# Values scratch layout, expert store shape, combine-phase row-number staging and vector-queue order in the recurrent attention/MoE kernel

A Trainium2 kernel in raw Bass, reviewed for correctness before it was run.

## The reference

~~~python
import numpy as np
import jax
import jax.numpy as jnp
def _softmax(x, axis=-1):
    return jax.nn.softmax(x, axis=axis)
def _gelu(x):
    return jax.nn.gelu(x, approximate=True)
def _silu(x):
    return jax.nn.silu(x)
def _sigmoid(x):
    return jax.nn.sigmoid(x)
def _layernorm(x, axis=-1, eps=1e-05):
    m = jnp.mean(x, axis=axis, keepdims=True)
    v = jnp.var(x, axis=axis, keepdims=True)
    return (x - m) / jnp.sqrt(v + eps)
def _scatter_add(tgt, idx, src, axis=0):
    return tgt.at[idx].add(src)
def _segment_sum(src, seg, n):
    return jax.ops.segment_sum(src, seg, n)
kernel_name = 'mk_recurrent_d1_jaxref_r4_1a93d0'
def setup_inputs(seed: int=0):
    np.random.seed(seed)
    _w = jnp.asarray
    def _L0_attn_setup():
        import jax, jax.numpy as jnp
        import numpy as np
        B, S, D = (2, 512, 256)
        H, DH = (16, 64)
        DQL, DKVL = (128, 128)
        DR = 64
        TOPK = 64
        LN_EPS = 1e-05
        ROPE_BASE = 10000.0
        def _rope_tables(seq_len, dim):
            inv_freq = 1.0 / ROPE_BASE ** (np.arange(0, dim, 2, dtype=np.float32) / dim)
            t = np.arange(seq_len, dtype=np.float32)
            freqs = np.outer(t, inv_freq)
            cos = np.concatenate([np.cos(freqs), np.cos(freqs)], -1)[:, ::2]
            sin = np.concatenate([np.sin(freqs), np.sin(freqs)], -1)[:, ::2]
            return (jnp.asarray(cos), jnp.asarray(sin))
        def _apply_rope_subspace(x, d_rope):
            s = x.shape[-2]
            cos, sin = _rope_tables(s, d_rope)
            xr, xp = (x[..., :d_rope], x[..., d_rope:])
            e, o = (xr[..., 0::2], xr[..., 1::2])
            rot = jnp.stack([e * cos - o * sin, e * sin + o * cos], axis=-1).reshape(xr.shape)
            return jnp.concatenate([rot, xp], axis=-1)
        def _reference_tuple_inner(x, w_down_q, w_down_kv, w_up_q, w_up_k, w_up_v, w_out, ln_scale, ln_bias):
            b, s, d = x.shape
            residual = x
            mu = jnp.mean(x, axis=-1, keepdims=True)
            var = jnp.mean((x - mu) ** 2, axis=-1, keepdims=True)
            h = (x - mu) * jax.lax.rsqrt(var + LN_EPS) * ln_scale + ln_bias
            c_q = h @ w_down_q.T
            c_kv = h @ w_down_kv.T
            q = (c_q @ w_up_q.T).reshape(b, s, H, DH).transpose(0, 2, 1, 3)
            k = (c_kv @ w_up_k.T).reshape(b, s, H, DH).transpose(0, 2, 1, 3)
            v = (c_kv @ w_up_v.T).reshape(b, s, H, DH).transpose(0, 2, 1, 3)
            q = _apply_rope_subspace(q, DR)
            k = _apply_rope_subspace(k, DR)
            scale = 1.0 / np.sqrt(DH).astype(np.float32)
            scores = jnp.einsum('bhqd,bhkd->bhqk', q, k) * scale
            _, indices = jax.lax.top_k(scores, min(TOPK, s))
            attn = jax.nn.softmax(scores, axis=-1)
            out = jnp.einsum('bhqk,bhkd->bhqd', attn, v)
            out = out.transpose(0, 2, 1, 3).reshape(b, s, H * DH)
            out = out @ w_out.T + residual
            return (out, indices.astype(jnp.int64))
        key = jax.random.key(seed)
        ks = jax.random.split(key, 7)
        init = lambda k, shape: jax.random.normal(k, shape, jnp.float32) * 0.02
        return {'x': jax.random.normal(ks[0], (B, S, D), jnp.float32), 'w_down_q': init(ks[1], (DQL, D)), 'w_down_kv': init(ks[2], (DKVL, D)), 'w_up_q': init(ks[3], (H * DH, DQL)), 'w_up_k': init(ks[4], (H * DH, DKVL)), 'w_up_v': init(ks[5], (H * DH, DKVL)), 'w_out': init(ks[6], (D, H * DH)), 'ln_scale': jnp.ones((D,), jnp.float32), 'ln_bias': jnp.zeros((D,), jnp.float32)}
    _L0_attn_in = _L0_attn_setup()
    def _L0_ffn_setup():
        import jax, jax.numpy as jnp
        import numpy as np
        NUM_EXPERTS = 8
        TOP_K = 2
        CAP_RATIO = 1.25
        INIT_STD = 0.02
        key = jax.random.key(seed)
        k1, k2, k3, k4 = jax.random.split(key, 4)
        B, T, H, F = (4, 512, 256, 1024)
        x = jax.random.normal(k1, (B, T, H), jnp.float32)
        router_w = jax.random.normal(k2, (NUM_EXPERTS, H), jnp.float32) * INIT_STD
        w1 = jax.random.normal(k3, (NUM_EXPERTS, H, F), jnp.float32) * INIT_STD
        w2 = jax.random.normal(k4, (NUM_EXPERTS, F, H), jnp.float32) * INIT_STD
        return {'x': x, 'router_w': router_w, 'w1': w1, 'w2': w2}
    _L0_ffn_in = _L0_ffn_setup()
    _d = {'L0_attn_x': _L0_attn_in['x'], 'L0_attn_w_down_q': _L0_attn_in['w_down_q'], 'L0_attn_w_down_kv': _L0_attn_in['w_down_kv'], 'L0_attn_w_up_q': _L0_attn_in['w_up_q'], 'L0_attn_w_up_k': _L0_attn_in['w_up_k'], 'L0_attn_w_up_v': _L0_attn_in['w_up_v'], 'L0_attn_w_out': _L0_attn_in['w_out'], 'L0_attn_ln_scale': _L0_attn_in['ln_scale'], 'L0_attn_ln_bias': _L0_attn_in['ln_bias'], 'L0_ffn_router_w': _L0_ffn_in['router_w'], 'L0_ffn_w1': _L0_ffn_in['w1'], 'L0_ffn_w2': _L0_ffn_in['w2']}
    _x0 = _d['L0_attn_x']
    _d['L0_attn_x'] = jax.random.normal(jax.random.fold_in(jax.random.key(seed), 1), (8, 1024, 256), dtype=_x0.dtype)
    del _x0
    return _d
def reference(L0_attn_x, L0_attn_w_down_q, L0_attn_w_down_kv, L0_attn_w_up_q, L0_attn_w_up_k, L0_attn_w_up_v, L0_attn_w_out, L0_attn_ln_scale, L0_attn_ln_bias, L0_ffn_router_w, L0_ffn_w1, L0_ffn_w2):
    def _L0_attn_ref(x, w_down_q, w_down_kv, w_up_q, w_up_k, w_up_v, w_out, ln_scale, ln_bias):
        import jax, jax.numpy as jnp
        import numpy as np
        B, S, D = (2, 512, 256)
        H, DH = (16, 64)
        DQL, DKVL = (128, 128)
        DR = 64
        TOPK = 64
        LN_EPS = 1e-05
        ROPE_BASE = 10000.0
        def _rope_tables(seq_len, dim):
            inv_freq = 1.0 / ROPE_BASE ** (np.arange(0, dim, 2, dtype=np.float32) / dim)
            t = np.arange(seq_len, dtype=np.float32)
            freqs = np.outer(t, inv_freq)
            cos = np.concatenate([np.cos(freqs), np.cos(freqs)], -1)[:, ::2]
            sin = np.concatenate([np.sin(freqs), np.sin(freqs)], -1)[:, ::2]
            return (jnp.asarray(cos), jnp.asarray(sin))
        def _apply_rope_subspace(x, d_rope):
            s = x.shape[-2]
            cos, sin = _rope_tables(s, d_rope)
            xr, xp = (x[..., :d_rope], x[..., d_rope:])
            e, o = (xr[..., 0::2], xr[..., 1::2])
            rot = jnp.stack([e * cos - o * sin, e * sin + o * cos], axis=-1).reshape(xr.shape)
            return jnp.concatenate([rot, xp], axis=-1)
        def _reference_tuple_inner(x, w_down_q, w_down_kv, w_up_q, w_up_k, w_up_v, w_out, ln_scale, ln_bias):
            b, s, d = x.shape
            residual = x
            mu = jnp.mean(x, axis=-1, keepdims=True)
            var = jnp.mean((x - mu) ** 2, axis=-1, keepdims=True)
            h = (x - mu) * jax.lax.rsqrt(var + LN_EPS) * ln_scale + ln_bias
            c_q = h @ w_down_q.T
            c_kv = h @ w_down_kv.T
            q = (c_q @ w_up_q.T).reshape(b, s, H, DH).transpose(0, 2, 1, 3)
            k = (c_kv @ w_up_k.T).reshape(b, s, H, DH).transpose(0, 2, 1, 3)
            v = (c_kv @ w_up_v.T).reshape(b, s, H, DH).transpose(0, 2, 1, 3)
            q = _apply_rope_subspace(q, DR)
            k = _apply_rope_subspace(k, DR)
            scale = 1.0 / np.sqrt(DH).astype(np.float32)
            scores = jnp.einsum('bhqd,bhkd->bhqk', q, k) * scale
            _, indices = jax.lax.top_k(scores, min(TOPK, s))
            attn = jax.nn.softmax(scores, axis=-1)
            out = jnp.einsum('bhqk,bhkd->bhqd', attn, v)
            out = out.transpose(0, 2, 1, 3).reshape(b, s, H * DH)
            out = out @ w_out.T + residual
            return (out, indices.astype(jnp.int64))
        return _reference_tuple_inner(x, w_down_q, w_down_kv, w_up_q, w_up_k, w_up_v, w_out, ln_scale, ln_bias)[0]
    def _L0_ffn_ref(x, router_w, w1, w2):
        import jax, jax.numpy as jnp
        import numpy as np
        NUM_EXPERTS = 8
        TOP_K = 2
        CAP_RATIO = 1.25
        INIT_STD = 0.02
        B, T, H = x.shape
        E, K = (NUM_EXPERTS, TOP_K)
        xf = x.reshape(-1, H)
        N = xf.shape[0]
        P = N * K
        capacity = int(CAP_RATio * N * K / E) + 1 if False else int(CAP_RATIO * N * K / E) + 1
        logits = xf @ router_w.T
        probs = jax.nn.softmax(logits, axis=-1)
        k_probs, k_idx = jax.lax.top_k(probs, K)
        k_probs = k_probs / jnp.sum(k_probs, axis=-1, keepdims=True)
        flat_e = k_idx.reshape(-1)
        onehot = jax.nn.one_hot(flat_e, E, dtype=jnp.int32)
        rank = jnp.take_along_axis(jnp.cumsum(onehot, axis=0) - 1, flat_e[:, None], axis=1)[:, 0]
        keep = rank < capacity
        slot = jnp.minimum(rank, capacity - 1)
        token_id = jnp.arange(P) // K
        dispatched = jnp.where(keep[:, None], xf[token_id], 0.0)
        buf = jnp.zeros((E, capacity, H), x.dtype).at[flat_e, slot].add(dispatched)
        h = jax.nn.silu(jnp.einsum('ech,ehf->ecf', buf, w1))
        out_buf = jnp.einsum('ecf,efh->ech', h, w2)
        pair_out = out_buf[flat_e, slot] * keep[:, None].astype(x.dtype)
        combined = jnp.sum(pair_out.reshape(N, K, H) * k_probs[..., None], axis=1)
        return combined.reshape(B, T, H) + x
    x = L0_attn_x
    xn = _layernorm(x, axis=-1)
    s = _L0_attn_ref(xn, L0_attn_w_down_q, L0_attn_w_down_kv, L0_attn_w_up_q, L0_attn_w_up_k, L0_attn_w_up_v, L0_attn_w_out, L0_attn_ln_scale, L0_attn_ln_bias)
    g = _silu(_L0_ffn_ref(xn, L0_ffn_router_w, L0_ffn_w1, L0_ffn_w2))
    x = x + s * g
    return x
_drawn_inputs = setup_inputs
def setup_inputs(seed=0):
    import zlib
    import numpy as np
    out = dict(_drawn_inputs(seed))
    spreads = {'L0_attn_ln_scale': (1.0, 0.6), 'L0_attn_ln_bias': (0.0, 0.8)}
    factors = {'L0_attn_w_down_q': 8.0,
     'L0_attn_w_down_kv': 8.0,
     'L0_attn_w_up_q': 8.0,
     'L0_attn_w_up_k': 8.0,
     'L0_attn_w_up_v': 8.0,
     'L0_attn_w_out': 8.0}
    for name, (base, spread) in spreads.items():
        noise = np.random.default_rng([zlib.crc32(name.encode()), seed]).standard_normal(out[name].shape)
        drawn = base * np.exp(spread * noise) if base else spread * noise
        out[name] = jnp.asarray(drawn.astype(out[name].dtype))
    for name, factor in factors.items():
        out[name] = (out[name] * factor).astype(out[name].dtype)
    return out
~~~

## The kernel before

This version passed the check below.

Parts that the change does not touch are left out, as marked.

~~~python
from contextlib import ExitStack
import numpy as np
import concourse.bass as bass
from concourse import mybir
F32, F32R, I32 = mybir.dt.float32, mybir.dt.float32r, mybir.dt.int32
ALU, ACT, AX = mybir.AluOpType, mybir.ActivationFunctionType, mybir.AxisListType
P = 128
NBATCH, S, D = 8, 1024, 256
H, DH, DL = 16, 64, 128
NE, FF = 8, 1024
NTOK = NBATCH * S
NT = NTOK // P
TB = S // P
KD = D // P
HALF = 512
NH2 = S // HALF
HP = H // 2
NPAIR = NBATCH * HP
KT = S // P
CAP = int(1.25 * NTOK * 2 / NE) + 1
SLOT_P = 122
SLOT_T = 21
CAPP = SLOT_P * SLOT_T
PART_T = 3
PARTS = SLOT_T // PART_T
PW = PART_T * SLOT_P
NF = FF // P
NSLOT = NE * CAPP
EPS = 1e-5
FAR = float(1 << 20)
SCALE = 1.0 / 8.0
class At:
    def __init__(self, base, off):
        self.base, self.off, self.u = base, off, off % 2
    def n(self, k=1, add=0):
        return self.base * (2 * k) + (self.off * k + add)
    def same(self, k, add=0):
        return self.base * k + ((self.off // 2) * k + add)
    def next(self, d):
        return At(self.base, self.off + d)
def wait(eng, sem, value):
# ... lines 42 to 46 left out
class Phase:
    def __init__(self, nc, ctx, tag):
        self.nc, self.ctx, self.tag = nc, ctx, tag
    def sb(self, name, shape, dt=F32):
        return self.ctx.enter_context(self.nc.sbuf_tensor(f"{self.tag}_{name}", shape, dt))
    def ps(self, name, shape):
        return self.ctx.enter_context(self.nc.psum_tensor(f"{self.tag}_{name}", shape, F32))
    def sem(self, name):
        return self.ctx.enter_context(self.nc.semaphore(f"{self.tag}_{name}"))
    def block(self):
        return self.ctx.enter_context(self.nc.Block())
def project_phase(nc, io, scr, keep):
    with ExitStack() as ctx:
# ... lines 60 to 92 left out
        NCONST = 16 * 6
        XNT, HT, CKV, CQ, V = 0, 2, 4, 5, 6
        ITEMS = V + TB
        PASSES = ((0, 0), (0, 1), (1, 0))
# ... lines 97 to 99 left out
        def _(e):
            e.dma_start(keep["ident"][:, :], io["ident"]).then_inc(s_const, 16)
            e.dma_start(rw[:, :, :], io["rwT"].rearrange("(k p) e -> p k e", p=P)).then_inc(s_const, 16)
            e.dma_start(wd[:, 0, :, :], io["wdqT"].rearrange("(k p) m -> p k m", p=P)).then_inc(s_const, 16)
# ... lines 104 to 109 left out
            for s in s_cs:
                e.sem_inc(s, 32)
            for s in s_vs:
                e.sem_inc(s, 16)
            e.wait_ge(s_pwl, 1)
            for l in range(2):
                e.dma_start(scr["w"][:, :, :, l, :].rearrange("r w d p -> d r w p"), wpt[:, l, :, :, :].bitcast(F32)).then_inc(s_pws, 16)
            with e.Fori(0, NBATCH // 2) as it:
                for u in range(2):
                    a = At(it, u)
                    e.wait_ge(s_ln, a.n(8, 4))
                    e.dma_start(scr["xn"][a.n(), :, :].rearrange("(t p) d -> p t d", p=P), xn[u][:, :, :]).then_inc(s_xs[u], 16)
                    for x, j in ((1, 1), (2, 0)):
                        wait_apart(e, s_cl, a.n(2, x + 2), s_apart_s)
                        e.dma_start(scr["c"][a.n(), j, :, :, :], cpt[u][:, j, :, :].bitcast(F32)).then_inc(s_cs[u], 16)
                    for t in range(TB):
                        e.wait_ge(s_act, emptied(a, V + t))
                        e.dma_start(scr["v"][a.n(), :, :, t, :].rearrange("r p m -> p r m"),
                                    vsb[t % 4][:, :].rearrange("p (r m) -> p r m", r=HP)).then_inc(s_vs[t % 4], 16)
            for s in s_xs:
                e.wait_ge(s, 16 * (NBATCH // 2 + 1))
            for s in s_cs:
                e.wait_ge(s, 32 * (NBATCH // 2 + 1))
            for s in s_vs:
                e.wait_ge(s, 16 * (2 * NBATCH + 1))
            e.wait_ge(s_pws, 32)
        @blk.gpsimd
        def _(e):
            def load(a):
                e.dma_start(xin[a.u][:, :, :], io["x"][a.n(), :, :].rearrange("(t p) d -> p t d", p=P)).then_inc(s_x[a.u], 16)
            def deviations(a, k):
                wait_apart(e, s_ln, a.n(8, k + 2), s_apart)
                e.tensor_scalar(veps[:, :], mv[:, :, 1], EPS, None, ALU.add).then_inc(s_eps, 1)
                wait_apart(e, s_eps, a.n(2, k // 4 + 2), s_apart)
                e.tensor_tensor(out=rstd[:, :], in0=veps[:, :], in1=minus_half[:, :], op=ALU.pow).then_inc(s_ln, 1)
            def batch(a, more):
                deviations(a, 0)
                if more:
                    wait_apart(e, s_ln, a.n(8, -4), s_apart)
                    load(a.next(1))
                deviations(a, 4)
# ... lines 151 to 159 left out
        def _(e):
            def norm_stats(src):
                for t in range(TB):
                    last = e.bn_stats(stats[:, t, :], src[:, t, :])
                last.then_inc(s_ln, 1)
            def norm_apply(a, k, src, dst):
                wait_apart(e, s_ln, a.n(8, k + 1), s_apart_v)
                for t in range(TB):
# ... lines 168 to 173 left out
            def norms(a):
                u = a.u
                e.wait_ge(s_x[u], a.same(16, 16))
                norm_stats(xin[u])
                yield
                e.wait_ge(s_xs[u], a.same(16, 16))
                norm_apply(a, 0, xin[u], xn[u])
                yield
# ... lines 182 to 185 left out
                yield
            def batch(a, following):
                for _ in range(3):
                    if following:
                        next(following)
                e.wait_ge(s_lgf, a.n(1, 1))
                e.tensor_copy(keep["logits"][:, bass.ds(a.n(TB * NE), TB * NE)], lg[:, :, :].rearrange("p t e -> p (t e)")).then_inc(s_lgd, 1)
                e.wait_ge(s_cs[a.u], a.same(32, 32))
                for x, j, item in ((1, 1, CKV), (2, 0, CQ)):
                    e.wait_ge(s_act, emptied(a, item))
# ... lines 196 to 214 left out
        def _(e):
# ... lines 216 to 221 left out
            with e.Fori(0, NBATCH // 2) as it:
                for u in range(2):
                    a = At(it, u)
                    def empty(k, dst, **affine):
                        e.wait_ge(s_pa, a.n(ITEMS, k + 1))
                        e.activation(dst, pa[k % 2][:, :], ACT.Identity, **affine).then_inc(s_act, 1)
                    for k in range(KD):
                        empty(XNT + k, xnT[:, k, :])
# ... lines 230 to 234 left out
                    for t in range(TB):
                        e.wait_ge(s_vs[t % 4], a.n(32, 16 + 16 * (t // 4)))
                        empty(V + t, vsb[t % 4][:, :])
        @blk.tensor
# ... lines 239 to 277 left out
def route_phase(nc, io, scr, keep):
    with ExitStack() as ctx:
        ph = Phase(nc, ctx, "rt")
        sb, ps, sem = ph.sb, ph.ps, ph.sem
        C = NT * NE
# ... lines 283 to 300 left out
        def _(e):
# ... lines 302 to 304 left out
            e.dma_start(tri[:, :], io["tri"]).then_inc(s_const, 16)
            e.dma_start(keep["tok"][:, :], io["tok"]).then_inc(s_const, 16)
            e.wait_ge(s_zero, 1)
            e.dma_start(scr["table"].rearrange("(p n) o -> p (n o)", p=SLOT_P), zero[:, :]).then_inc(s_const, 16)
            e.wait_ge(s_const, 96)
        @blk.gpsimd
# ... lines 311 to 317 left out
        def _(e):
            e.wait_ge(s_const, 96)
            e.wait_ge(s_oh, 1)
            e.matmul(pp[:, :], tri[:, :], both.rearrange("p t e -> p (t e)"), start=True, stop=True)
            e.matmul(pt[:, :], ones[:, :], both.rearrange("p t e -> p (t e)"), start=True, stop=True).then_inc(s_mm, 1)
        @blk.vector
        def _(e):
# ... lines 325 to 366 left out
def attend_phase(nc, io, scr, keep):
    with ExitStack() as ctx:
        ph = Phase(nc, ctx, "at")
        sb, ps, sem = ph.sb, ph.ps, ph.sem
        NG = 8
        UNITS = NH2 * KT
        NSLOT_Q = S // P
        QB = HALF // P
        rows = [slice(0, DH), slice(DH, P)]
        bank = [slice(n * HALF, (n + 1) * HALF) for n in range(NH2)]
        PASSES = ((0, 0), (0, 1), (1, 0))
# ... lines 378 to 393 left out
        NADD = KT - 2
        ADDED = (1, 1, 2, 3, 4, 4, 5, 6)
# ... lines 396 to 431 left out
        Q, K = 0, 1
# ... lines 433 to 436 left out
        def run(e, prologue, body, tail):
# ... lines 438 to 446 left out
            for n in range(NPAIR - 5, NPAIR):
                i = At(0, n)
                body(i, i.next(-1), NPAIR - 1 - n)
            tail(At(0, NPAIR - 1))
        @blk.sync
        def _(e):
            def load_w(j, x):
                e.dma_start(w[x][j.u][:, :, :].bitcast(F32), scr["w"][j.n() % HP, x, :, :, :]).then_inc(s_ld[x][j.u], 16)
            def load_c(j, x):
                e.dma_start(c[x][:, :, :].bitcast(F32), scr["c"][j.n() // HP, x, :, :, :]).then_inc(s_ld[x][j.u], 16)
            def load(j, x):
                wait_apart(e, s_pr, projected(j.next(-1), x, 1), s_apart_s)
                load_w(j, x)
                load_c(j, x)
            def load_v(j):
                wait_apart(e, s_pv, j.n(UNITS, -UNITS), s_apart_s)
                e.dma_start(v[j.u][:, :, :], scr["v"][j.n() // HP, j.n() % HP, :, :, :]).then_inc(s_ldv[j.u], 16)
            def swap_rows(j, x):
                wait_apart(e, s_rot[x], j.n(), s_apart_s)
                e.wait_ge(s_raw[x], j.n(2, 2))
                for o in range(2):
                    e.dma_start(swp[x][o:P:2, :], raw[x][1 - o:P:2, :]).then_inc(s_swp[x], 16)
            def spread(i, n):
                e.wait_ge(s_de, i.n(2, n + 1))
                for k in range(4):
                    e.dma_start(denc[n][:, k, :], den[n][32 * k:32 * k + 1, :].rearrange("o (p k) -> o p k", p=P)).then_inc(s_denc[n], 16)
            def broadcast(i, n):
                e.wait_ge(s_recc, i.n(2, n + 1))
                e.dma_start(scr["rec"][i.n(), :, bank[n]].rearrange("h (p k) -> p h k", p=P), recc[n][:, :, :]).then_inc(s_recd[n], 16)
                e.wait_ge(s_recd[n], i.n(16, 16))
                for h in range(2):
                    e.dma_start(rec[n][rows[h], :], scr["rec"][i.n(), h, bank[n]].unsqueeze(0).broadcast_to((DH, HALF))).then_inc(s_rec[n], 16)
            def store(i):
                e.wait_ge(s_ot, i.n(2, 2))
# ... lines 481 to 532 left out
        def _(e):
            def body(i, *_):
                wait_apart(e, s_scat, i.n(32, 0), s_apart)
                e.tensor_copy(fill_i[:, :], keep["fill"][:, i.n(), :])
                e.tensor_copy(tok_i[:, :], keep["tok"][:, bass.ds(i.n(), 1)]).then_inc(s_idx, 1)
                wait_apart(e, s_idx, i.n(1, 1), s_apart)
                for k in range(2):
                    e.indirect_dma_start(out=scr["table"], out_offset=bass.IndirectOffsetOnAxis(ap=fill_i[:, k:k + 1], axis=0),
                                         in_=tok_i[:, :], in_offset=None, bounds_check=NSLOT - 1, oob_is_err=False).then_inc(s_scat, 16)
            run(e, lambda: None, body, lambda i: e.wait_ge(s_scat, 32 * NPAIR))
        @blk.vector
        def _(e):
# ... lines 545 to 577 left out
            def add_keys(i, n, k):
                a, first = k // (KT // 2), k % (KT // 2) == 1
                e.wait_ge(s_exp, i.n(UNITS, KT * n + k + 1))
                acc = sums[n][a][:, :, :]
                if not first:
                    e.wait_ge(s_sum, i.n(2 * NADD, NADD * n + ADDED[k] - 1))
                elif a == 0:
                    wait(e, s_df, i.n(2, n - 1))
                e.tensor_tensor(out=acc, in0=ex[k - 1][:, :, :] if first else acc, in1=ex[k][:, :, :], op=ALU.add).then_inc(s_sum, 1)
            def add_two(i, u):
                n, k = u // KT, u % KT
# ... lines 589 to 591 left out
            def recip(i, n):
# ... lines 593 to 596 left out
                e.reciprocal(recc[n][:, :, :], dsum[n][:, :, :]).then_inc(s_recc, 1)
            def normalise(i, n):
                e.wait_ge(s_rec[n], i.n(32, 32))
                e.wait_ge(s_osb, i.n(2, n + 1))
                if n == 0:
                    e.wait_ge(s_store[i.u], i.same(16, 16))
                e.tensor_tensor(out=oT[i.u][:, bank[n]], in0=osb[n][i.u][:, :], in1=rec[n][:, :], op=ALU.mult).then_inc(s_ot, 1)
            def prologue():
# ... lines 605 to 625 left out
                for x in (Q, K):
                    low(first, x)
                    turn_cos(second, x)
                    turn_sin(second, x)
                    turn_add(second, x)
            def body(i, prev, ahead):
                one, two = i.next(1), i.next(2)
                older = prev and not (isinstance(i.n(), int) and i.n() < 2)
                more, most = ahead >= 1, ahead >= 2
                for g in range(NG):
                    if g < 3 or more:
                        maximum(*(slot_of(i, g - 1) if g else (i, 5)), 1, s_x)
                    if g == 0 and more:
                        fold(one)
                    if g == 1 and more:
                        key_steps(one)
                    if g == 3 and most:
                        turn_cos(two, Q)
                    if g == 4 and more:
                        low(one, K)
                    if g == 5 and most:
                        turn_add(two, Q)
                    if g == 6 and prev:
                        normalise(prev, 0)
                    if g == 7 and most:
                        turn_sin(two, K)
                    if g < 2 or more:
                        maximum(*slot_of(i, g), 0, s_y)
                    if g:
                        add_two(i, 2 * g - 2)
                    elif prev:
                        add_two(prev, UNITS - 2)
                    if g == 1 and more:
                        low(one, Q)
                    if g == 2 and older:
                        normalise(prev.next(-1), 1)
                    if g == 3 and prev:
                        recip(prev, 0)
                    if g == 3 and most:
                        turn_sin(two, Q)
                    if g == 5 and most:
                        turn_cos(two, K)
                    if g == 7 and most:
                        turn_add(two, K)
                    if g == 7 and prev:
                        recip(prev, 1)
            def tail(i):
                add_two(i, UNITS - 2)
                normalise(i.next(-1), 1)
                for n in range(NH2):
                    recip(i, n)
                    normalise(i, n)
            run(e, prologue, body, tail)
        @blk.scalar
        def _(e):
            def exps(i, u):
                k, n = u % KT, u // KT
                e.wait_ge(s_st, i.n(UNITS, u + 1))
                wait(e, s_pv, i.n(UNITS, u - KT + 1))
                wait(e, s_sum, i.n(2 * NADD, NADD * (n - 1) + ADDED[k]))
                e.activation(ex[k][:, :, :], st[u % 2][:, :, :], ACT.Exp, scale=SCALE).then_inc(s_exp, 1)
# ... lines 687 to 704 left out
            def out_copy(i, n):
                e.wait_ge(s_pv, i.n(UNITS, KT * (n + 1)))
                wait(e, s_ot, i.n(2, n - 3))
                e.activation(osb[n][i.u][:, :], pv[n][:, :], ACT.Copy).then_inc(s_osb, 1)
# ... lines 709 to 781 left out
        def _(e):
            def scores(i, u):
# ... lines 784 to 798 left out
                mm.then_inc(s_st, 1)
            def values(i, u, emptied, behind=True):
                n, kt = u // KT, u % KT
                if u == 0:
                    e.wait_ge(s_ldv[i.u], i.same(16, 16))
                if kt == 0:
                    emptied(n)
# ... lines 806 to 837 left out
            def turn_maxima(j, n):
                for h in range(2):
                    e.wait_ge(s_tr[h], j.n(NSLOT_Q, QB * (n + 1)))
                e.transpose(pv[n][0:2 * QB, 0:P], mx[n][:, :], keep["ident"][:, :]).then_inc(s_tf, 1)
            def project(j, x, n, dst):
                if n == 0:
                    e.wait_ge(s_ld[x][j.u], j.same(32, 32))
                for ws, cs in PASSES:
                    mm = e.matmul(dst[:, :], w[x][j.u][:, ws, :], c[x][:, cs, bank[n]], start=(ws + cs == 0), stop=(ws == 1))
# ... lines 847 to 942 left out
def experts_phase(nc, io, scr, keep, seam):
    with ExitStack() as ctx:
        ph = Phase(nc, ctx, "ex")
        sb, ps, sem = ph.sb, ph.ps, ph.sem
        STEPS = NE // 2 * PARTS
        HL = 2
        PASSES = ((0, 0), (0, 1), (1, 0))
# ... lines 950 to 973 left out
        def _(e):
            e.dma_start(slots[:, :, :], scr["table"].rearrange("(e p t) o -> p e (t o)", e=NE, p=SLOT_P)).then_inc(s_slots, 16)
            def load(expert, q):
                e.dma_start(raw[q][:, 0:KD * FF].rearrange("p (k f) -> p k f", k=KD), io["w1"][expert, :, :].rearrange("(k p) f -> p k f", p=P)).then_inc(s_w[q], 16)
                e.dma_start(raw[q][:, KD * FF:].rearrange("p (k d) -> p k d", k=NF), io["w2"][expert, :, :].rearrange("(k p) d -> p k d", p=P)).then_inc(s_w[q], 16)
            load(0, 0)
            e.wait_ge(s_g[0], 48)
            load(1, 1)
            with e.Fori(1, NE // 2) as pr:
# ... lines 983 to 986 left out
            e.dma_start(raw[0][:, :].rearrange("p (r s) -> p r s", r=HP),
                        scr["o"].rearrange("(b r) p s -> b p r s", r=HP)[0, :, :, 0:TB // 2 * P]).then_inc(seam["o"], 16)
            e.wait_ge(s_split[1], NE // 2 * 4)
            e.dma_start(wraw, io["woT"].rearrange("(r p) d -> p r d", p=P)).then_inc(s_wo, 16)
            e.wait_ge(s_wl, 1)
            for k, rows in enumerate((scr["xn"], io["x"])):
                e.dma_start(raw[1][:, k * TB * D:(k + 1) * TB * D].rearrange("p (t d) -> p t d", t=TB),
                            rows[0, :, :].rearrange("(t p) d -> p t d", p=P)).then_inc(seam["x"], 16)
            e.wait_ge(seam["o"], 16)
            e.wait_ge(seam["x"], 32)
        @blk.gpsimd
        def _(e):
            e.wait_ge(s_slots, 16)
            def gather(n, q, first):
                a = At(n, q)
                if not first:
                    wait_apart(e, s_tr, a.n(1, -1), s_apart)
                col = (n // PARTS) * (2 * SLOT_T) + (n % PARTS) * PART_T + q * SLOT_T
                e.tensor_copy(idx[q][:, :], slots[:, :, :].rearrange("p e t -> p (e t)")[:, bass.ds(col, PART_T)]).then_inc(s_idx, 1)
                wait_apart(e, s_idx, a.n(1, 1), s_apart)
                for c in range(PART_T):
                    e.indirect_dma_start(out=xg[q][:, c, :], out_offset=None, in_=scr["xn"].rearrange("b s d -> (b s) d"),
                                         in_offset=bass.IndirectOffsetOnAxis(ap=idx[q][:, c:c + 1], axis=0)).then_inc(s_g[q], 16)
            for q in range(2):
                gather(0, q, True)
# ... lines 1012 to 1015 left out
        def _(e):
            def split_weights(pr, q):
                e.wait_ge(s_w[q], pr * 32 + 32)
                wait(e, s_o, pr * (2 * PARTS) + (q - 1) if not isinstance(pr, int) or pr else 0)
                n1 = KD * FF
                flat = ((w1[q][:, :, :, :].rearrange("p s k f -> p s (k f)"), raw[q][:, 0:n1]),
# ... lines 1022 to 1028 left out
                e.wait_ge(s_tr, a.n(1, 1))
                wait(e, s_h, a.n(NF, -NF))
                e.tensor_copy(xT[a.u][:, 0, :, :], ptr[:, :, 0:PW]).then_inc(s_xh, 1)
                e.wait_ge(s_xh, a.n(1, 1))
                e.tensor_tensor(out=xT[a.u][:, 1, :, :], in0=ptr[:, :, 0:PW], in1=xT[a.u][:, 0, :, :].bitcast(F32), op=ALU.subtract).then_inc(s_xT, 1)
            def hidden(a):
                q = a.u
                for f in range(0, NF, 2):
                    e.wait_ge(s_silu, a.n(NF, f + 2))
                    if f == 0:
                        wait(e, s_o, a.n(1, -1))
                    e.tensor_copy(hT[q][:, 0, f:f + 2, :], hs[:, f:f + 2, :]).then_inc(s_hh, 1)
                    e.wait_ge(s_hh, a.n(NF // 2, f // 2 + 1))
                    e.tensor_tensor(out=hT[q][:, 1, f:f + 2, :], in0=hs[:, f:f + 2, :], in1=hT[q][:, 0, f:f + 2, :].bitcast(F32), op=ALU.subtract).then_inc(s_hT, 1)
            def outputs(a):
                e.wait_ge(s_os[a.u], a.same(16, 16))
                e.wait_ge(s_o, a.n(1, 1))
                e.tensor_copy(out[a.u][:, :, :], po[0:SLOT_P, :, 0:D]).then_inc(s_oe, 1)
            split_weights(0, 0)
            turned(At(0, 0))
            split_weights(0, 1)
            def parts(n, last_of_pair):
                hidden(At(n, 0))
                turned(At(n, 1))
                outputs(At(n, 0))
                hidden(At(n, 1))
                if not last_of_pair:
                    turned(At(n, 2))
                    outputs(At(n, 1))
            parts(0, False)
            with e.Fori(1, PARTS - 1) as n:
                parts(n, False)
            def seam(pr):
                n = pr * PARTS + (PARTS - 1)
# ... lines 1063 to 1069 left out
                split_weights(pr + 1, 1)
            with e.Fori(0, NE // 2 - 1) as pr:
                seam(pr)
                with e.Fori(0, PARTS - 1) as g:
                    parts(pr * PARTS + g + PARTS, False)
            hidden(At(STEPS - 1, 0))
            turned(At(STEPS - 1, 1))
            outputs(At(STEPS - 1, 0))
            e.wait_ge(s_wh, 1)
            e.tensor_tensor(out=wo[1][:, :, :], in0=wraw, in1=wo[0][:, :, :].bitcast(F32), op=ALU.subtract).then_inc(s_wl, 1)
            hidden(At(STEPS - 1, 1))
            outputs(At(STEPS - 1, 1))
        @blk.scalar
        def _(e):
            for q in range(2):
                e.sem_inc(s_os[q], 16)
            def silus(a):
                for f in range(NF):
                    e.wait_ge(s_h, a.n(NF, f + 1))
                    wait(e, s_hT, a.n(NF // 2, f // 2 + 1 - NF // 2))
                    e.activation(hs[:, f, :], phid[f % 2][:, 0:PW], ACT.Silu).then_inc(s_silu, 1)
            def store(n, q):
                a = At(n, q)
                e.wait_ge(s_oe, a.n(1, 1))
                dst = scr["eo"].rearrange("(e p g c) d -> e g p (c d)", e=NE, p=SLOT_P, g=PARTS)
                e.dma_start(dst[(n // PARTS) * 2 + q, n % PARTS, :, :], out[q][:, :, :].rearrange("p c d -> p (c d)")).then_inc(s_os[q], 16)
            silus(At(0, 0))
            silus(At(0, 1))
            with e.Fori(1, STEPS - 1) as n:
                silus(At(n, 0))
                store(n - 1, 0)
                silus(At(n, 1))
                store(n - 1, 1)
            e.wait_ge(s_wo, 16)
            e.activation(wo[0][:, :, :], wraw, ACT.Copy).then_inc(s_wh, 1)
            silus(At(STEPS - 1, 0))
            store(STEPS - 2, 0)
            silus(At(STEPS - 1, 1))
            store(STEPS - 2, 1)
            store(STEPS - 1, 0)
            store(STEPS - 1, 1)
            for q in range(2):
                e.wait_ge(s_os[q], 16 * (STEPS + 1))
        @blk.tensor
        def _(e):
            def turn(a, first=False):
                e.wait_ge(s_g[a.u], a.same(48, 48))
                if not first:
                    e.wait_ge(s_xT, a.n())
                for c in range(PART_T):
                    for k in range(KD):
                        mm = e.transpose(ptr[:, k, c * SLOT_P:(c + 1) * SLOT_P], xg[a.u][:, c, k * P:(k + 1) * P], keep["ident"][0:SLOT_P, 0:SLOT_P])
                mm.then_inc(s_tr, 1)
            def hidden(n, q):
                a = At(n, q)
                e.wait_ge(s_split[q], (n // PARTS) * 4 + 4)
                e.wait_ge(s_xT, a.n(1, 1))
                for f in range(NF):
# ... lines 1128 to 1132 left out
                    mm.then_inc(s_h, 1)
            def down(n, q, first=False):
                a = At(n, q)
                if not first:
# ... lines 1137 to 1164 left out
def combine_phase(nc, io, scr, keep, seam):
    with ExitStack() as ctx:
        ph = Phase(nc, ctx, "cb")
        sb, ps, sem = ph.sb, ph.ps, ph.sem
        CT = TB // 2
        LEAD = TB - 2
        PASSES = ((0, 0), (0, 1), (1, 0))
        stage, wo = seam["stage"], seam["wo"]
        raw = [stage[0][:, :].rearrange("p (r s) -> p r s", r=HP), sb("raw1", [P, HP, CT * P])[:, :, :]]
        oT = [[sb(f"oT{k}{w}", [P, HP, CT * P], F32R) for w in range(2)] for k in range(2)]
        early = [stage[1][:, k * TB * D:(k + 1) * TB * D].rearrange("p (t d) -> p t d", t=TB) for k in range(2)]
        xn = [early[0], sb("xn1", [P, TB, D])[:, :, :]]
        x = [early[1], sb("x1", [P, TB, D])[:, :, :]]
        res = [sb(f"res{u}", [P, TB, D]) for u in range(2)]
        NG = TB
        idx = [sb(f"idx{k}", [P, 2], I32) for k in range(NG)]
        eo = [[sb(f"eo{k}{j}", [P, D]) for j in range(2)] for k in range(NG)]
        att = [sb(f"att{k}", [P, D]) for k in range(2)]
        mix = [sb(f"mix{k}", [P, D]) for k in range(2)]
        gate = [sb(f"gate{k}", [P, D]) for k in range(2)]
        g2 = sb("g2", [P, TB, 2])
        pj = [ps(f"pj{k}", [P, HALF]) for k in range(2)]
        s_oh, s_ol = (sem(n) for n in ("oh", "ol"))
        s_pj, s_att, s_mix, s_silu, s_mul, s_res, s_idx, s_g2 = (sem(n) for n in ("pj", "att", "mix", "silu", "mul", "res", "idx", "g2"))
        s_apart = sem("apart")
        s_o = [seam["o"], sem("o1")]
        s_ld = [seam["x"], sem("ld1")]
        s_g = [sem(f"rows{k}") for k in range(NG)]
        s_st = [sem(f"st{u}") for u in range(2)]
        blk = ph.block()
        def piece(q):
# ... lines 1196 to 1198 left out
        def _(e):
            def load_o(a, k):
                e.dma_start(raw[k][:, :, :], scr["o"].rearrange("(b r) p s -> b p r s", r=HP)[a.n(), :, :, k * CT * P:(k + 1) * CT * P]).then_inc(s_o[k], 16)
            def load_x(a):
                e.dma_start(xn[a.u][:, :, :], scr["xn"][a.n(), :, :].rearrange("(t p) d -> p t d", p=P)).then_inc(s_ld[a.u], 16)
                e.dma_start(x[a.u][:, :, :], io["x"][a.n(), :, :].rearrange("(t p) d -> p t d", p=P)).then_inc(s_ld[a.u], 16)
            def store(a):
                e.wait_ge(s_res, a.n(TB, TB + 2))
                e.dma_start(io["out"][a.n(), :, :].rearrange("(t p) d -> p t d", p=P), res[a.u][:, :, :]).then_inc(s_st[a.u], 16)
            def batch(a, more, after):
                if more:
                    e.wait_ge(s_ol, a.n(TB, 2 * CT))
# ... lines 1211 to 1217 left out
            for u in range(2):
                e.sem_inc(s_st[u], 16)
            load_o(At(0, 0), 1)
            e.wait_ge(s_g[0], 32)
            load_x(At(0, 1))
            e.wait_ge(s_ol, CT)
            load_o(At(0, 1), 0)
            with e.Fori(0, NBATCH // 2 - 1) as it:
                for u in range(2):
                    batch(At(it, u), True, True)
            batch(At(0, NBATCH - 2), True, False)
            batch(At(0, NBATCH - 1), False, False)
            for u in range(2):
                e.wait_ge(s_st[u], 16 * (NBATCH // 2 + 1))
        @blk.gpsimd
        def _(e):
            def gather(b, t, first):
                k = t % NG
                if not first:
                    wait_apart(e, s_mix, b * (2 * TB) + 2 * (t - NG + 1), s_apart)
                e.tensor_copy(idx[k][:, :], keep["read"][:, b * TB + t, :]).then_inc(s_idx, 1)
                wait_apart(e, s_idx, b * TB + (t + 1), s_apart)
                for j in range(2):
                    e.indirect_dma_start(out=eo[k][j][:, :], out_offset=None, in_=scr["eo"],
                                         in_offset=bass.IndirectOffsetOnAxis(ap=idx[k][:, j:j + 1], axis=0)).then_inc(s_g[k], 16)
            for t in range(TB):
                gather(0, t, t < NG)
            with e.Fori(1, NBATCH) as b:
                for t in range(TB):
                    gather(b, t, False)
        @blk.vector
        def _(e):
            def low(a, q):
                src, hi, lo = piece(q)
                e.wait_ge(s_oh, a.n(TB, q + 1))
                e.tensor_tensor(out=lo, in0=src, in1=hi.bitcast(F32), op=ALU.subtract).then_inc(s_ol, 1)
            def tile(a, t, back, ahead):
                u, k = a.u, t % 2
                e.wait_ge(s_res, a.n(TB, t + 1))
                e.wait_ge(s_pj, a.n(TB, t + 1))
                e.tensor_tensor(out=att[k][:, :], in0=pj[k][:, 0:D], in1=xn[u][:, t, :], op=ALU.add).then_inc(s_att, 1)
                e.wait_ge(s_g[t % NG], a.n(32, 32))
                e.scalar_tensor_tensor(out=mix[k][:, :], in0=eo[t % NG][0][:, :], scalar=g2[:, t, 0:1], in1=xn[u][:, t, :], op0=ALU.mult, op1=ALU.add).then_inc(s_mix, 1)
                if back:
                    gated(*back)
                e.wait_ge(s_mix, a.n(2 * TB, 2 * t + 1))
                e.scalar_tensor_tensor(out=mix[k][:, :], in0=eo[t % NG][1][:, :], scalar=g2[:, t, 1:2], in1=mix[k][:, :], op0=ALU.mult, op1=ALU.add).then_inc(s_mix, 1)
                if back:
                    residual(*back)
# ... lines 1267 to 1272 left out
            def residual(a, t):
                e.wait_ge(s_mul, a.n(TB, t + 1))
                e.tensor_tensor(out=res[a.u][:, t, :], in0=att[t % 2][:, :], in1=x[a.u][:, t, :], op=ALU.add).then_inc(s_res, 1)
            def batch(a, back, more):
                e.wait_ge(s_ld[a.u], a.same(32, 32))
                e.wait_ge(s_st[a.u], a.same(16, 16))
                if back:
                    e.wait_ge(s_mix, a.n(2 * TB, 0))
                e.tensor_copy(g2[:, :, :], keep["gate"][:, bass.ds(a.n(TB), TB), :]).then_inc(s_g2, 1)
                e.wait_ge(s_g2, a.n(1, 1))
                for t in range(TB):
# ... lines 1284 to 1297 left out
        def _(e):
            def high(a, q):
# ... lines 1300 to 1304 left out
                e.activation(hi, src, ACT.Copy).then_inc(s_oh, 1)
            def batch(a, more):
                for t in range(TB):
                    q = t + LEAD
                    if q < TB:
                        high(a, q)
                    elif more:
                        high(a.next(1), q - TB)
                    e.wait_ge(s_mix, a.n(2 * TB, 2 * (t + 1)))
                    e.activation(gate[t % 2][:, :], mix[t % 2][:, :], ACT.Silu).then_inc(s_silu, 1)
            for q in range(LEAD):
# ... lines 1316 to 1322 left out
        def _(e):
            def tile(a, t, first):
                w, cols = t // CT, slice(t % CT * P, (t % CT + 1) * P)
                if t % 2 == 0:
# ... lines 1327 to 1334 left out
            for u in range(2):
                for t in range(TB):
                    tile(At(0, u), t, u == 0 and t < 2)
            with e.Fori(1, NBATCH // 2) as it:
                for u in range(2):
                    for t in range(TB):
                        tile(At(it, u), t, False)
def build(nc, io):
    with ExitStack() as ctx:
        def scratch(name, shape, dt=F32):
            return nc.dram_tensor(f"scr_{name}", shape, dt, kind="Internal").ap()
        scr = {
            "xn": scratch("xn", [NBATCH, S, D]),
            "c": scratch("c", [NBATCH, 2, DL, 2, S]),
            "w": scratch("w", [HP, 2, DL, 2, P]),
            "v": scratch("v", [NBATCH, HP, P, KT, P]),
            "o": scratch("o", [NPAIR, P, S]),
            "rec": scratch("rec", [NPAIR, 2, S]),
            "table": scratch("table", [NSLOT, 1], I32),
            "eo": scratch("eo", [NSLOT, D]),
        }
        def sb(name, shape, dt=F32):
            return ctx.enter_context(nc.sbuf_tensor(f"keep_{name}", shape, dt))
        keep = {
            "ident": sb("ident", [P, P]),
            "logits": sb("logits", [P, NT * NE]),
            "tok": sb("tok", [P, NT], I32),
            "gate": sb("gate", [P, NT, 2]),
            "fill": sb("fill", [P, NT, 2], I32),
            "read": sb("read", [P, NT, 2], I32),
        }
        project_phase(nc, io, scr, keep)
        route_phase(nc, io, scr, keep)
        attend_phase(nc, io, scr, keep)
        with ExitStack() as late:
            seam = {
                "stage": [late.enter_context(nc.sbuf_tensor(f"seam_stage{q}", [P, KD * FF + NF * D], F32)) for q in range(2)],
                "wo": [late.enter_context(nc.sbuf_tensor(f"seam_wo{w}", [P, HP, D], F32R)) for w in range(2)],
                "o": late.enter_context(nc.semaphore("seam_o")),
                "x": late.enter_context(nc.semaphore("seam_x")),
# ... lines 1375 to 1377 left out
def shape_constants():
# ... lines 1379 to 1383 left out
    e = np.tile(np.arange(NE, dtype=np.float32), NT)
# ... lines 1385 to 1394 left out
def kernel(**inputs):
# ... lines 1396 to 1416 left out
    io = {k: nc.dram_tensor(f"in_{k}", v.shape, mybir.dt.from_np(v.dtype), kind="ExternalInput").ap() for k, v in arrays.items()}
    io["out"] = nc.dram_tensor("out_0", [NBATCH, S, D], F32, kind="ExternalOutput").ap()
# ... lines 1419 to 1422 left out
~~~

## The change

The change trims DMA and Pool overhead in several phases. The values scratch becomes token-major, so each projection store writes whole 4 KiB rows. Each 122-row expert store is split into 112 and 10 rows, so that the bulk can spread over all 16 DMA engines. In the combine phase the gather row numbers are copied once per batch into a double buffer, and the next batch's copy is issued early so that its wait is hidden. One normalise step of the attention phase also moves slightly earlier in the vector queue.

~~~diff
--- before.py
+++ after.py
@@ -19,8 +19,9 @@
 KT = S // P
 CAP = int(1.25 * NTOK * 2 / NE) + 1
 SLOT_P = 122
 SLOT_T = 21
+EVEN_P = SLOT_P // 16 * 16
 CAPP = SLOT_P * SLOT_T
 PART_T = 3
 PARTS = SLOT_T // PART_T
 PW = PART_T * SLOT_P
@@ -123,10 +124,9 @@
                         wait_apart(e, s_cl, a.n(2, x + 2), s_apart_s)
                         e.dma_start(scr["c"][a.n(), j, :, :, :], cpt[u][:, j, :, :].bitcast(F32)).then_inc(s_cs[u], 16)
                     for t in range(TB):
                         e.wait_ge(s_act, emptied(a, V + t))
-                        e.dma_start(scr["v"][a.n(), :, :, t, :].rearrange("r p m -> p r m"),
-                                    vsb[t % 4][:, :].rearrange("p (r m) -> p r m", r=HP)).then_inc(s_vs[t % 4], 16)
+                        e.dma_start(scr["v"][a.n(), :, t, :], vsb[t % 4][:, :]).then_inc(s_vs[t % 4], 16)
             for s in s_xs:
                 e.wait_ge(s, 16 * (NBATCH // 2 + 1))
             for s in s_cs:
                 e.wait_ge(s, 32 * (NBATCH // 2 + 1))
@@ -459,9 +459,9 @@
                 load_w(j, x)
                 load_c(j, x)
             def load_v(j):
                 wait_apart(e, s_pv, j.n(UNITS, -UNITS), s_apart_s)
-                e.dma_start(v[j.u][:, :, :], scr["v"][j.n() // HP, j.n() % HP, :, :, :]).then_inc(s_ldv[j.u], 16)
+                e.dma_start(v[j.u][:, :, :], scr["v"].rearrange("b p t (r m) -> b r p t m", r=HP)[j.n() // HP, j.n() % HP, :, :, :]).then_inc(s_ldv[j.u], 16)
             def swap_rows(j, x):
                 wait_apart(e, s_rot[x], j.n(), s_apart_s)
                 e.wait_ge(s_raw[x], j.n(2, 2))
                 for o in range(2):
@@ -638,8 +638,10 @@
                     if g == 0 and more:
                         fold(one)
                     if g == 1 and more:
                         key_steps(one)
+                    if g == 2 and older:
+                        normalise(prev.next(-1), 1)
                     if g == 3 and most:
                         turn_cos(two, Q)
                     if g == 4 and more:
                         low(one, K)
@@ -656,10 +658,8 @@
                     elif prev:
                         add_two(prev, UNITS - 2)
                     if g == 1 and more:
                         low(one, Q)
-                    if g == 2 and older:
-                        normalise(prev.next(-1), 1)
                     if g == 3 and prev:
                         recip(prev, 0)
                     if g == 3 and most:
                         turn_sin(two, Q)
@@ -1040,9 +1040,9 @@
                     e.tensor_copy(hT[q][:, 0, f:f + 2, :], hs[:, f:f + 2, :]).then_inc(s_hh, 1)
                     e.wait_ge(s_hh, a.n(NF // 2, f // 2 + 1))
                     e.tensor_tensor(out=hT[q][:, 1, f:f + 2, :], in0=hs[:, f:f + 2, :], in1=hT[q][:, 0, f:f + 2, :].bitcast(F32), op=ALU.subtract).then_inc(s_hT, 1)
             def outputs(a):
-                e.wait_ge(s_os[a.u], a.same(16, 16))
+                e.wait_ge(s_os[a.u], a.same(32, 32))
                 e.wait_ge(s_o, a.n(1, 1))
                 e.tensor_copy(out[a.u][:, :, :], po[0:SLOT_P, :, 0:D]).then_inc(s_oe, 1)
             split_weights(0, 0)
             turned(At(0, 0))
@@ -1081,9 +1081,9 @@
             outputs(At(STEPS - 1, 1))
         @blk.scalar
         def _(e):
             for q in range(2):
-                e.sem_inc(s_os[q], 16)
+                e.sem_inc(s_os[q], 32)
             def silus(a):
                 for f in range(NF):
                     e.wait_ge(s_h, a.n(NF, f + 1))
                     wait(e, s_hT, a.n(NF // 2, f // 2 + 1 - NF // 2))
@@ -1091,9 +1091,10 @@
             def store(n, q):
                 a = At(n, q)
                 e.wait_ge(s_oe, a.n(1, 1))
                 dst = scr["eo"].rearrange("(e p g c) d -> e g p (c d)", e=NE, p=SLOT_P, g=PARTS)
-                e.dma_start(dst[(n // PARTS) * 2 + q, n % PARTS, :, :], out[q][:, :, :].rearrange("p c d -> p (c d)")).then_inc(s_os[q], 16)
+                for rows in (slice(0, EVEN_P), slice(EVEN_P, SLOT_P)):
+                    e.dma_start(dst[(n // PARTS) * 2 + q, n % PARTS, rows, :], out[q][rows, :, :].rearrange("p c d -> p (c d)")).then_inc(s_os[q], 16)
             silus(At(0, 0))
             silus(At(0, 1))
             with e.Fori(1, STEPS - 1) as n:
                 silus(At(n, 0))
@@ -1108,9 +1109,9 @@
             store(STEPS - 2, 1)
             store(STEPS - 1, 0)
             store(STEPS - 1, 1)
             for q in range(2):
-                e.wait_ge(s_os[q], 16 * (STEPS + 1))
+                e.wait_ge(s_os[q], 32 * (STEPS + 1))
         @blk.tensor
         def _(e):
             def turn(a, first=False):
                 e.wait_ge(s_g[a.u], a.same(48, 48))
@@ -1176,9 +1177,9 @@
         xn = [early[0], sb("xn1", [P, TB, D])[:, :, :]]
         x = [early[1], sb("x1", [P, TB, D])[:, :, :]]
         res = [sb(f"res{u}", [P, TB, D]) for u in range(2)]
         NG = TB
-        idx = [sb(f"idx{k}", [P, 2], I32) for k in range(NG)]
+        idx = [sb(f"idx{u}", [P, TB, 2], I32) for u in range(2)]
         eo = [[sb(f"eo{k}{j}", [P, D]) for j in range(2)] for k in range(NG)]
         att = [sb(f"att{k}", [P, D]) for k in range(2)]
         mix = [sb(f"mix{k}", [P, D]) for k in range(2)]
         gate = [sb(f"gate{k}", [P, D]) for k in range(2)]
@@ -1230,22 +1231,29 @@
             for u in range(2):
                 e.wait_ge(s_st[u], 16 * (NBATCH // 2 + 1))
         @blk.gpsimd
         def _(e):
-            def gather(b, t, first):
+            def numbers(a):
+                e.tensor_copy(idx[a.u][:, :, :], keep["read"][:, bass.ds(a.n(TB), TB), :]).then_inc(s_idx, 1)
+            def gather(a, t, first):
                 k = t % NG
                 if not first:
-                    wait_apart(e, s_mix, b * (2 * TB) + 2 * (t - NG + 1), s_apart)
-                e.tensor_copy(idx[k][:, :], keep["read"][:, b * TB + t, :]).then_inc(s_idx, 1)
-                wait_apart(e, s_idx, b * TB + (t + 1), s_apart)
+                    wait_apart(e, s_mix, a.n(2 * TB, 2 * (t - NG + 1)), s_apart)
                 for j in range(2):
                     e.indirect_dma_start(out=eo[k][j][:, :], out_offset=None, in_=scr["eo"],
-                                         in_offset=bass.IndirectOffsetOnAxis(ap=idx[k][:, j:j + 1], axis=0)).then_inc(s_g[k], 16)
-            for t in range(TB):
-                gather(0, t, t < NG)
-            with e.Fori(1, NBATCH) as b:
+                                         in_offset=bass.IndirectOffsetOnAxis(ap=idx[a.u][:, t, j:j + 1], axis=0)).then_inc(s_g[k], 16)
+            def batch(a, first, more):
+                wait_apart(e, s_idx, a.n(1, 1), s_apart)
                 for t in range(TB):
-                    gather(b, t, False)
+                    gather(a, t, first)
+                    if t == 0 and more:
+                        numbers(a.next(1))
+            numbers(At(0, 0))
+            batch(At(0, 0), True, True)
+            with e.Fori(0, NBATCH // 2 - 1) as it:
+                for off in (1, 2):
+                    batch(At(it, off), False, True)
+            batch(At(0, NBATCH - 1), False, False)
         @blk.vector
         def _(e):
             def low(a, q):
                 src, hi, lo = piece(q)
@@ -1346,9 +1354,9 @@
         scr = {
             "xn": scratch("xn", [NBATCH, S, D]),
             "c": scratch("c", [NBATCH, 2, DL, 2, S]),
             "w": scratch("w", [HP, 2, DL, 2, P]),
-            "v": scratch("v", [NBATCH, HP, P, KT, P]),
+            "v": scratch("v", [NBATCH, P, KT, H * DH]),
             "o": scratch("o", [NPAIR, P, S]),
             "rec": scratch("rec", [NPAIR, 2, S]),
             "table": scratch("table", [NSLOT, 1], I32),
             "eo": scratch("eo", [NSLOT, D]),
~~~

## The check

The check is the build for the chip, then a run in the instruction-level simulator with its race detector on. The run must end, and the outputs must be finite and agree with the reference within bounds. The ways it can end:

A. it passes
B. a data race: two accesses to the same memory (SBUF, PSUM or DRAM) that nothing orders, a PSUM bank conflict among them
C. a semaphore race: a wait that different increments can meet, or an increment or clear that is not ordered with a wait and can change what the wait sees
D. deadlock or hang: instructions wait on each other for ever, whether the build finds the cycle, the simulator stops, or the run times out
E. NaN or inf turns up in an output or on the way
F. wrong values: finite, but they differ from the reference by more than the check allows
G. a read of memory that was never written or still holds another tile's data, or an access out of bounds
H. the build refuses the kernel: no space, an operand or instruction that the hardware rules do not allow, or a check of the builder such as low-precision accumulation
I. the chip stops the program with an error

## The review, before the run

**Row numbers in the combine phase (least trust).** `idx` was eight buffers, one per `eo` slot. The old `gather` first waited for `s_mix` to reach `16b + 2(t-7)`, and only then overwrote `idx[k]`. That count means the vector engine has finished tile (b-1, t). The vector engine had waited on `s_g[t]` first, so the gather that read `idx[k]` was complete.

Now there are two buffers of `[P, TB, 2]`, and `numbers(a.next(1))` runs inside `batch(b)` after `gather(a, 0, ...)`. It writes `idx[(b+1) % 2]`, the buffer that all sixteen gathers of batch b-1 used as offsets. The latest wait before it is gather (b, 0)'s `wait_apart(e, s_mix, a.n(2 * TB, 2 * (t - NG + 1)), s_apart)`, worth `16(b-1) + 2`. This proves only tile 0 of batch b-1 consumed.

Take b = 1, the first loop trip with `off = 1`. The wait is `s_mix >= 2`, then `numbers(At(it, 2))` rewrites all of `idx[0]`. Gathers (0, 1) to (0, 7) read `idx[0][:, 1..7, :]`. Their completion is seen only through `s_g[1..7]`, which the vector engine waits on in later tiles. The `s_idx` wait covers the copy before the gather, not the gather before the next copy. The same gap recurs for b = 2 to 6.

Only Pool program order is left: the indirect DMAs are issued before the copy. The Trainium skill's GPSIMD page says consecutive Pool instructions do not order the cores against each other, and the DMAs are asynchronous until their semaphore arrives. The kernel does not lean on queue order for the vector engine's rewrites of `att[k]` and `g2`. `tile` waits on `s_res` before rewriting `att[k]`, which the shown code reads only on the vector engine. The `g2` reload waits for `s_mix` at `16b`. Placing `numbers` after gather (b, 7), whose wait is `16b`, would have closed the gap. The one escape is a detector that counts offsets as consumed in order at issue.

**Other combine counts.** `numbers` runs for batches 0 to 7, so `s_idx` reaches 8, and batch b waits for b+1. Batches are 0, then 1 to 6 from three trips of `(1, 2)`, then 7. The `eo` reuse wait equals the old one. `At(it, 2).u` is 0, as needed. Safe.

**Expert stores.** `EVEN_P` is 112, and rows 112 to 121 form the second DMA. Two DMAs give 32 per store. The initial increment is 32, `outputs` waits `a.same(32, 32)`, which is 32n+32, and the final wait is 32·29 = 928 = 32 + 28·32. Store n cannot issue before `outputs(n)`, so a later store cannot fill the count. Both slices are disjoint in SBUF and DRAM. Safe.

**Values scratch.** The store is `[P, 1024]` to `scr["v"][b, :, t, :]`. The load view `b p t (r m) -> b r p t m`, indexed by batch and pair, gives `[P, KT, P]` with the same column meaning r·128+m. Dtypes are unchanged. The `s_vs` increments stay at 16 per store and are drained at the end of the phase. Safe.

**Moved normalise.** `normalise(prev.next(-1), 1)` now precedes `maximum(*slot_of(i, 2), 0, s_y)` and `add_two(i, 2)`. Its producer `recip` sits at g = 7 of the previous body. The order of `s_ot` increments is unchanged, and it still precedes the next `recip(prev, 1)`, which protects `rec[1]`. A hang needs the sync queue to require one of those two vector steps before `broadcast(i-2, 1)`. The sync body is not shown, but `load_v` and `swap_rows` as shown do not directly need them. Small risk.

**Build and numerics.** Index APs are `[P, 1]`, the copies are int32 to int32 with values below 2^24, and space is essentially unchanged. No arithmetic changes.

A 0.30, B 0.57, C 0.02, D 0.04, E 0.01, F 0.02, G 0.01, H 0.02, I 0.01

Forecast: B

## The result

The version failed with a data race.

~~~text
RaceCondition: Single-core race (core 0)
WRITE(cb_idx0) without proper synchronization with prior op READ(cb_idx0) that updates cb_rows1 to 16, but this WRITE only waited on cb_rows1 >= 0.
Prior Instruction I-9751 :  PL DMACopy out=[dt.float32@cb_eo10_set:[[256, 128], [1, 256]]] in=[dt.float32@scr_eo_set:[[256, 20496], [1, 256]], dt.int32@cb_idx0_set+2:[[16, 128], [1, 1]], R[Pool_last_index_9749]] queue=qPoolDynamic mode=Copy oob_is_err=True cce_op=AluOpType.bypass single_packet=False ant_dge_precooked=False  update:S[cb_rows1]+=16
Current Instruction I-9814 :  PL TensorCopy out=[dt.int32@cb_idx0_set:[[16, 128], [1, 16]]] in=[dt.int32@keep_read_set:R[Pool_tmp_9823][[128, 128], [1, 16]]]  update:S[cb_idx]++1
~~~

## The repair

A later version passed the same check. Against the failing version:

~~~diff
--- before.py
+++ after.py
@@ -1228,31 +1228,31 @@
                     batch(At(it, u), True, True)
             batch(At(0, NBATCH - 2), True, False)
             batch(At(0, NBATCH - 1), False, False)
             for u in range(2):
                 e.wait_ge(s_st[u], 16 * (NBATCH // 2 + 1))
         @blk.gpsimd
         def _(e):
             def numbers(a):
                 e.tensor_copy(idx[a.u][:, :, :], keep["read"][:, bass.ds(a.n(TB), TB), :]).then_inc(s_idx, 1)
-            def gather(a, t, first):
+            def gather(a, t, first, ahead):
                 k = t % NG
                 if not first:
                     wait_apart(e, s_mix, a.n(2 * TB, 2 * (t - NG + 1)), s_apart)
+                if ahead:
+                    numbers(a.next(1))
                 for j in range(2):
                     e.indirect_dma_start(out=eo[k][j][:, :], out_offset=None, in_=scr["eo"],
                                          in_offset=bass.IndirectOffsetOnAxis(ap=idx[a.u][:, t, j:j + 1], axis=0)).then_inc(s_g[k], 16)
             def batch(a, first, more):
                 wait_apart(e, s_idx, a.n(1, 1), s_apart)
                 for t in range(TB):
-                    gather(a, t, first)
-                    if t == 0 and more:
-                        numbers(a.next(1))
+                    gather(a, t, first, more and t == TB - 1)
             numbers(At(0, 0))
             batch(At(0, 0), True, True)
             with e.Fori(0, NBATCH // 2 - 1) as it:
                 for off in (1, 2):
                     batch(At(it, off), False, True)
             batch(At(0, NBATCH - 1), False, False)
         @blk.vector
         def _(e):
             def low(a, q):
~~~

## Which parts matter

Each of these was run through the same check:

- the repair without its part at lines 1241 to 1241 (from `for j in range(2):`) of the failing version: deadlocked ("DeadlockException: Deadlock detected! / simulate(): machine quiescent with 43 timeline(s) still parked — deadlock: /   core 0 I-10203: parked on SemWait { wait: SyncWait { sync_type: semaphore, id: 228, ant_name: Some("cb_rows0"), wait_mode: sem_ge_reg, wait_value: None, wait_reg: Some("DVE_tmp_10200") }, receive_overhead_ns: 7 }")

## Why

**The fault.** Two lines of the combine phase's Pool program cause it. In `batch`, `if t == 0 and more:` is followed by `numbers(a.next(1))`. `numbers` overwrites the whole of `idx[(b+1) % 2]`, the buffer that all sixteen gathers of batch b-1 read their offsets from. The latest wait before it is in `gather(a, 0, ...)`: `wait_apart(e, s_mix, a.n(2 * TB, 2 * (t - NG + 1)), s_apart)`. With `TB = NG = 8` this is 16b + 2(0 - 7).

**Order of events.** In the message the read is at `cb_idx0_set+2`, which is `idx[0][:, 1, 0]`. It fills `cb_eo10`, which is `eo[1][0]`. It takes `cb_rows1` to 16, the first increment of that semaphore. So the reader is batch 0, t = 1, j = 0.

The writer copies from `keep_read` at an offset held in a register and targets `idx[0]`. The first such write after batch 0 is on the first loop trip, it = 0 and off = 1. There `a.n()` is 1 and `a.next(1)` is `At(it, 2)`.

On that trip the wait is `s_mix >= 2`. Each tile raises `s_mix` twice, so the value 2 means tile 0 of batch 0 is done. The vector engine had waited on `s_g[0] >= 32` by then. Its wait on `s_g[1]` comes in tile 1, later in its queue. Nothing the Pool engine has waited for says anything about `cb_rows1`, hence "only waited on cb_rows1 >= 0". Pool issues the DMA before the copy, and the check does not accept that order as completion.

Gathers t = 2 to 7 are equally uncovered by the counts. The pattern repeats for b = 2 to 6, alternating the buffers. The tool stopped at the first pair, so these are not run.

The earlier version was sound because `idx` had one buffer per `eo` slot. Before rewriting `idx[t]` it waited for 16b + 2(t - 7). That is 16(b-1) + 2(t+1), the end of tile t of batch b-1.

**The repair.** The call moves into `gather`, between the `s_mix` wait and the loop that issues the two DMAs, and it fires only at `t == TB - 1`. There the wait is 16b + 2(7 - 7) = 16b. That count needs all eight tiles of batch b-1, and each tile waited for its own `s_g[t]` before its first `s_mix` increment. So all sixteen gathers have completed before the overwrite.

In batch 0 `first` skips the wait, but the copy then writes `idx[1]`, which nothing has read yet. This is a cure: the missing completion is now waited for.

**What the run of parts shows.** Without the inserted `if ahead:` and its `numbers` call, only `numbers(At(0, 0))` is left, so `s_idx` stays at 1. Pool finishes batch 0's gathers and then stops at the head of batch 1 on `wait_apart(e, s_idx, a.n(1, 1), s_apart)`, which needs 2. The gathers of batch 1 come after that wait. The vector engine's wait on `s_g[0]` for batch 1 needs 64, and 32 have come. That agrees with the parked wait on `cb_rows0`.

This run proves the copy must happen somewhere. It does not prove where. The position is settled by the arithmetic, the message and the passing version. The new parameter and the changed call carry the condition, and the early call at `t == 0` is removed.

**Unrelated lines.** The repair leaves the values scratch, the split expert stores and the moved `normalise` as they were, and it passes. Placing `numbers` after the DMAs of t = 7 should be equally ordered; not run.

## On a chip

Harm is possible: an early overwrite would make a gather of the older batch fetch expert rows that belong to another batch's tokens, giving wrong values and no error. This rests on the Trainium skill's GPSIMD page, which says consecutive Pool instructions are not a barrier between its cores, and on its DMA page, which has Q7 cores generate the descriptors of Pool-issued DMAs. Nothing shown settles when the offsets are read on silicon, nor how often the copy would catch them.

## The review in hindsight

The review was right and named the buffer, both instructions and the trip. The deciding step was turning the wait into a number: "This proves only tile 0 of batch b-1 consumed", worked out for b = 1 as `s_mix >= 2` against gathers (0, 1) to (0, 7). The tool reported the read by gather (0, 1), first in that list.

The doubt it kept, that a detector might count offsets as consumed in order at issue, is closed by the message: the read is held open until `cb_rows1` reaches 16. Its suggested place, after gather (b, 7) with wait `16b`, relies on the same count as the repair, which puts the copy just after that wait and before the DMAs. The places it called safe or of small risk (expert stores, values scratch, moved normalise) stayed in the version that passed. No real flaw is visible in its reasoning.

## What to carry to other kernels

When per-slot buffers are merged into one larger double buffer, one write replaces what many readers used, so the wait before it must cover every one of those readers and not just the first. Put the first trip's numbers into the wait and list which reads that value proves complete. The offsets of an indirect DMA count as still being read until its full completion increment has arrived, so issuing a later copy from the same engine does not order the two. A prefetch that is moved earlier to hide latency has to be checked against every earlier DMA that may still use the buffer.
